# A change to a kernel

A Trainium2 kernel in Tile for eight cores. Each change is traced through the code before it is run; then its result is given, and at the end why.

## The inputs

From the reference program:

~~~python
kernel_name = 'mk_seq_postln_d1_jaxref_r4_d491ce'
~~~

The reference program's inputs, by name, type and shape, before any split over the cores:

~~~text
L0_attn_x: bfloat16 [2, 2048, 256]
L0_attn_Wq_w: bfloat16 [256, 256]
L0_attn_Wq_b: bfloat16 [256]
L0_attn_Wk_w: bfloat16 [256, 256]
L0_attn_Wk_b: bfloat16 [256]
L0_attn_Wv_w: bfloat16 [256, 256]
L0_attn_Wv_b: bfloat16 [256]
L0_attn_convq_w: bfloat16 [256, 256, 3]
L0_attn_convq_b: bfloat16 [256]
L0_attn_convk_w: bfloat16 [256, 256, 3]
L0_attn_convk_b: bfloat16 [256]
L0_attn_qproj_w: bfloat16 [256, 512]
L0_attn_qproj_b: bfloat16 [256]
L0_attn_kproj_w: bfloat16 [256, 512]
L0_attn_kproj_b: bfloat16 [256]
L0_attn_tau1_w: bfloat16 [512, 1, 3]
L0_attn_tau1_b: bfloat16 [512]
L0_attn_tau2_w: bfloat16 [16, 512, 1]
L0_attn_tau2_b: bfloat16 [16]
L0_attn_del1_w: bfloat16 [512, 1, 3]
L0_attn_del1_b: bfloat16 [512]
L0_attn_del2_w: bfloat16 [16, 512, 1]
L0_attn_del2_b: bfloat16 [16]
L0_attn_out_w: bfloat16 [256, 256]
L0_attn_out_b: bfloat16 [256]
L0_ffn_weight: bfloat16 [256, 256]
L0_ffn_bias: bfloat16 [256]
L0_ffn_delta_w: bfloat16 [256, 8]
L0_ffn_delta_act: bfloat16 [1]
~~~

## The kernel

This version passes the check below. Parts that the changes do not touch are left out, as marked.

~~~python
from concourse import mybir
import concourse.bass as bass
f32 = mybir.dt.float32
bf16 = mybir.dt.bfloat16
i32 = mybir.dt.int32
ACT = mybir.ActivationFunctionType
ALU = mybir.AluOpType
AX = mybir.AxisListType
L, D = 2048, 256
GROUPS = [list(range(8))]
UQ = 256
NU = 16
# ... lines 13 to 21 left out
        p + "kproj_b": (h,),
    }
def kernel(tc, ins, outs):
    nc = tc.nc
    I = {k.replace("L0_attn_", "").replace("L0_ffn_", "f_"): v for k, v in ins.items()}
    out = outs[0]
    x = I["x"]
    pid = nc.partition_id()
    a_ = nc.snap(pid // 4)
    g_ = nc.snap(pid % 4)
    dr = nc.dram_tensor("gates", [8, 32, 512], bf16)
    with tc.tile_pool(name="sb", bufs=1) as sb, tc.tile_pool(
# ... lines 34 to 42 stand in the diff
        for k, n in enumerate(("tau1_w", "del1_w")):
            (nc.sync, nc.scalar)[k].dma_start(
                out=wd[:, k], in_=I[n].rearrange("(cc p par) one j -> p cc (par one j)", cc=2, p=128)
            )
        x_sb = sb.tile([128, 16, 256], bf16, name="x_sb")
        for q, e in enumerate((nc.sync, nc.scalar, nc.sync, nc.scalar)):
            e.dma_start(
                out=x_sb[:, 4 * q : 4 * q + 4, :],
                in_=x[0, 512 * q : 512 * q + 512, :].rearrange("(n p) c -> p n c", p=128),
            )
        C_sb, W_sb = {}, {}
        P_sb = sb.tile([128, 512], bf16, name="P_sb")
# ... lines 55 to 64 left out
        ident = sb.tile([128, 128], bf16, name="ident")
        zero = sb.tile([128, 512], bf16, name="zero")
        nc.vector.memset(ident[:], 1.0)
        nc.vector.memset(zero[:], 0.0)
        nc.gpsimd.affine_select(
            out=ident[:], in_=ident[:], compare_op=ALU.is_equal, fill=0.0, base=0,
# ... lines 71 to 75 left out
        for k, n in enumerate(("tau1_b", "del1_b")):
            nc.sync.dma_start(
                out=b1[:, 4 * k : 4 * k + 4].rearrange("p (cc par) -> p cc par", cc=2),
                in_=I[n].rearrange("(cc p par) -> p cc par", cc=2, p=128),
# ... lines 80 to 87 left out
        for n, e in (("k", nc.gpsimd), ("q", nc.sync)):
# ... lines 89 to 91 left out
            pb = sb.tile([128, 1], bf16, name="pb_" + n)
            for half in range(2):
                e.dma_start(
                    out=pb[64 * half : 64 * half + 64, :],
# ... lines 96 to 108 left out
        def late_loads():
# ... lines 110 to 122 left out
            nc.sync.dma_start(
                out=xr[:],
                in_=x.rearrange("one (qb g p) c -> (one g) p qb c", g=4, p=128)[bass.ds(g_, 1)].rearrange(
                    "one p qb c -> (one p) qb c"
                ),
            )
        E = mybir.EngineType
        with tc.manual_schedule(engines={E.PE, E.Activation, E.DVE, E.Pool}):
            warm = psO([128, 512])
            def dummies(n, t, first=True):
                for _ in range(n):
                    nc.tensor.matmul(
                        t[:, 256:512], lhsT=zero[:, 0:128], rhs=zero[:, 0:256],
                        start=first, stop=True, skip_group_check=True,
                    )
            gdum = sb.tile([1, 1], bf16, name="gdum")
            nc.scalar.activation(gdum[:], zero[0:1, 0:1], ACT.Gelu)
            dummies(14, warm)
# ... lines 141 to 143 left out
            QX = sb.tile([128, 2, 2048], bf16, name="QX")
            KX = sb.tile([128, 2, 2048], bf16, name="KX")
# ... lines 146 to 150 left out
            cb = {n: sb.tile([128, 1], f32, name="cb_" + n) for n in "qk"}
            for n in "qk":
                nc.vector.memset(cb[n][:], 0.0)
            for b in (32, 96):
                nc.vector.memset(cb["q"][b : b + 16], 1.0)
                nc.vector.memset(cb["q"][b : b + 1], 0.0)
                nc.vector.memset(cb["k"][b : b + 1], 1.0)
            b1f = sb.tile([128, 8], f32, name="b1f")
            nc.gpsimd.tensor_copy(b1f[:], b1[:])
            b2h = sb.tile([32, 1], f32, name="b2h")
            nc.gpsimd.tensor_scalar(b2h[:], b2[:], 0.5, None, op0=ALU.mult)
            sel = sb.tile([128, 4, 2, 2, 128], bf16, name="sel")
            nc.gpsimd.memset(sel[:], 0.0)
            selD = sb.tile([128, 2, 128], bf16, name="selD")
# ... lines 165 to 173 stand in the diff
            nc.gpsimd.memset(selN[:], 0.0)
            VX = sb.tile([128, 16, 4, 32], bf16, name="VX")
            nc.gpsimd.memset(VX[:], 1.0)
            for q4 in range(4):
                hh = q4 // 2
                rows = slice(32 * q4, 32 * q4 + 32)
                for c0, w, off in ((16 * hh, 16, 0), (32 + hh, 1, 16)):
                    nc.gpsimd.affine_select(
                        out=selN[rows, c0 : c0 + w], in_=selN[rows, c0 : c0 + w],
                        compare_op=ALU.not_equal, fill=1.0, base=-off,
                        pattern=[[-1, w]], channel_multiplier=1,
                    )
            dg = sb.tile([128, 18, 128], bf16, name="dg")
            wdf = sb.tile([128, 24], f32, name="wdf")
            nc.vector.tensor_copy(wdf[:], wd[:].rearrange("p a b c -> p (a b c)"))
            def diag(i0, i1):
                for i in range(i0, i1):
# ... lines 191 to 197 stand in the diff
                            pt[:, cc, 128 * n : 128 * n + 128],
                            x_sb[:, 4 * g4 + n, 128 * cc : 128 * cc + 128],
                            ident[:],
                        )
                dst = xT[:, :, 2 + 512 * g4 : 2 + 512 * g4 + 512]
                dummies(2, warm)
                if g4 % 2:
                    nc.scalar.copy(dst, pt[:])
                else:
                    nc.vector.tensor_copy(dst, pt[:])
                    diag(9 if g4 == 0 else 14, 14 if g4 == 0 else 18)
            xo = sb.tile([128, 2, 514], bf16, name="xo")
            nc.vector.tensor_copy(xo[:], xT[:, :, bass.ds(g_ * 512 + 1, 514)])
            gl = sb.tile([128, 8, 512], bf16, name="gl")
            pg = psO([128, 512])
            def conv_pe(i):
                pd = psA([128, 512])
# ... lines 215 to 220 left out
            def conv_ew(i, e):
                acc = sb.tile([128, 512], f32, name="acc%d" % i)
                cc = (i // 2) % 2
                e.tensor_scalar(acc[:], xo[:, cc, 0:512], wdf[:, 3 * i : 3 * i + 1], None, op0=ALU.mult)
                for j in (1, 2):
                    e.scalar_tensor_tensor(
                        acc[:], xo[:, cc, j : j + 512], wdf[:, 3 * i + j : 3 * i + j + 1], acc[:],
                        op0=ALU.mult, op1=ALU.add,
                    )
                return acc
            def gelu(i, t):
                nc.scalar.activation(gl[:, i, :], t[:], ACT.Gelu, bias=b1f[:, i : i + 1])
            def w2(i, first, last):
                nc.tensor.matmul(pg[:], lhsT=W2T[:, i, :], rhs=gl[:, i, :], start=first, stop=last)
            c6 = conv_ew(6, nc.vector)
            PT = sb.tile([128, 4, 128], bf16, name="PT")
            ptP = psB([128, 4, 128], bf16)
            ptW = psB([128, 4, 32], bf16)
# ... lines 239 to 245 stand in the diff
                        for oc in range(2):
                            nc.tensor.matmul(
                                pb_[:, qk, j, :],
                                lhsT=C_sb[n][:, oc, ic * 384 + j : ic * 384 + 384 : 3],
                                rhs=PT[:, 2 + oc, hs],
                                start=(oc == 0), stop=(oc == 1 and j != 1),
                            )
                        if j == 1:
                            nc.tensor.matmul(
                                pb_[:, qk, j, :], lhsT=ident[:], rhs=PT[:, ic, hs], start=False, stop=True
                            )
                nc.vector.tensor_copy(Bh[:, ic], pb_[:])
                nc.vector.tensor_tensor(Bl[:, ic], pb_[:], Bh[:, ic], op=ALU.subtract)
# ... lines 259 to 265 stand in the diff
                        for bt in (Bh, Bl):
                            nc.tensor.matmul(
                                pa_[:, qk, :], lhsT=W_sb[n][:, ic, 128 * cc : 128 * cc + 128],
                                rhs=bt[:, ic, qk].rearrange("p j h -> p (j h)"),
                                start=(k == 0), stop=(k == 3),
                            )
                            k += 1
                nc.scalar.copy(Ah[:, cc].rearrange("p a j h -> p a (j h)"), pa_[:])
                nc.vector.tensor_tensor(
                    Al[:, cc].rearrange("p a j h -> p a (j h)"), pa_[:],
                    Ah[:, cc].rearrange("p a j h -> p a (j h)"), op=ALU.subtract,
# ... lines 277 to 279 left out
            for k in range(4):
                nc.tensor.transpose(ptP[:, k, :], P_sb[:, 128 * k : 128 * k + 128], ident[:])
            nc.scalar.copy(PT[:], ptP[:])
# ... lines 283 to 286 left out
            for i in range(4):
                cc, par = i // 2, i % 2
                nc.tensor.transpose(
                    ptW[:, i, :], Wt2[:, cc * 256 + par : cc * 256 + 256 : 2], ident[0:32, 0:32]
                )
            nc.scalar.copy(W2T[:, 0:4, 0:16], ptW[:, :, 0:16])
            nc.scalar.copy(W2T[:, 4:8, 16:32], ptW[:, :, 16:32])
# ... lines 294 to 298 left out
            for k, i in enumerate((0, 1, 2, 3, 6, 4, 5, 7)):
                w2(i, k == 0, k == 7)
            tg = sb.tile([32, 512], f32, name="tg")
            nc.scalar.activation(tg[:], pg[0:32, :], ACT.Tanh, bias=b2h[:], scale=0.5)
            td = sb.tile([32, 512], bf16, name="td")
            nc.vector.tensor_scalar(td[:], tg[:], scl[:], scl[:], op0=ALU.mult, op1=ALU.add)
# ... lines 305 to 309 left out
            def tbload(c, half, e):
                src = dr[bass.ds(a_ * 4 + c, 1), bass.ds(g_ * 4, 4), 256 * half : 256 * half + 256]
                e.dma_start(
                    out=tb[64 * half : 64 * half + 64, c, :],
                    in_=src.rearrange("one h t -> (one h) t").unsqueeze(1).to_broadcast([4, 16, 256]),
                )
            for half, e in ((0, nc.sync), (1, nc.gpsimd)):
                tbload(0, half, e)
                src = dr.rearrange("(a pr hf) h t -> a hf pr h t", a=2, hf=2)[
                    bass.ds(a_, 1), half, :, bass.ds(g_ * 4 + 16, 4), :
                ]
                e.dma_start(
                    out=dl[64 * half : 64 * half + 4], in_=src.rearrange("one pr h t -> (one h) pr t")
                )
            for c in range(1, 4):
                for half in range(2):
                    tbload(c, half, nc.sync)
            foldA(0)
            foldA(1)
            for s, r0 in ((2, 0), (2, 16), (3, 48), (0, 0), (0, 48), (1, 16)):
                nc.vector.tensor_copy(
                    sel[:, s].rearrange("q a p (hh r) -> q (a p) hh r", hh=2)[:, :, :, r0 : r0 + 16],
                    ident[:].rearrange("q (ap hh d) -> q ap hh d", hh=2, d=16),
                )
            nc.vector.tensor_tensor(
                selD[:].rearrange("q p (hh r) -> q (p hh) r", hh=2)[:, :, 33], ident[:, 0:4], ident[:, 64:68],
                op=ALU.add,
            )
            btot, bed = {}, {}
            def biases(n):
                qk = "qk".index(n)
                bt_, pbias = bqk[n]
                pbz = psB([128, 4])
                for j in range(3):
                    k = 0
                    for ic in range(2):
                        for bt in (Bh, Bl):
                            for half in range(2):
                                nc.tensor.matmul(
                                    pbz[64 * half : 64 * half + 64, j : j + 1], lhsT=bt[:, ic, qk, j, :],
# ... lines 350 to 352 left out
                for oc in range(2):
                    for half in range(2):
                        nc.tensor.matmul(
                            pbz[64 * half : 64 * half + 64, 3:4], lhsT=PT[:, 2 + oc, 64 * qk : 64 * qk + 64],
# ... lines 357 to 362 left out
                nc.vector.tensor_reduce(tot[:], bc[:], axis=AX.X, op=ALU.add)
                btot[n], bed[n] = tot, bc
            hi = {"k": sb.tile([128, 2, 512], bf16, name="hi_k"), "q": sb.tile([128, 4, 256], bf16, name="hi_q")}
            lo = {"k": sb.tile([128, 2, 512], bf16, name="lo_k"), "q": sb.tile([128, 4, 256], bf16, name="lo_q")}
            qp = sb.tile([128, 4, 256], f32, name="qp")
            qf = sb.tile([128, 4, 256], f32, name="qf")
            def project(n, c, pool):
                qk = "qk".index(n)
                w = 512 if n == "k" else 256
                pp = pool([128, w])
                k = 0
                for cc in range(2):
                    for at in (Ah, Al):
                        for j in range(3):
                            for half in range(2):
                                t0 = 2 * w * c + w * half + j + 1
                                nc.tensor.matmul(
                                    pp[64 * half : 64 * half + 64, :], lhsT=at[:, cc, qk, j, :],
                                    rhs=xT[:, cc, t0 : t0 + w], start=(k == 0), stop=(k == 11),
                                )
                            k += 1
                        yield pp
                if c == 0:
                    nc.vector.tensor_tensor(pp[0:64, 0:1], pp[0:64, 0:1], bed[n][0:64, 0:1], op=ALU.subtract)
                elif c == (1 if n == "k" else 3):
                    nc.vector.tensor_tensor(
                        pp[64:128, w - 1 : w], pp[64:128, w - 1 : w], bed[n][64:128, 2:3], op=ALU.subtract
# ... lines 390 to 459 stand in the diff
                    for cc in range(2):
                        t0 = 2 + 128 * (8 * hf + n)
                        nc.tensor.matmul(
# ... lines 463 to 469 stand in the diff
            def owt(ch):
# ... lines 471 to 477 stand in the diff
                pob = psB([128, 256])
                for r in range(2):
                    nc.tensor.matmul(
# ... lines 481 to 487 stand in the diff
            sca = sb.tile([128, 17], f32, name="sca")
            scb = sb.tile([128, 17], f32, name="scb")
            rscb = sb.tile([128, 17], f32, name="rscb")
            wmul = sb.tile([128, 16], f32, name="wmul")
            fwf = sb.tile([128, 512], f32, name="fwf")
            def scales():
                nc.scalar.activation(sca[:, 0:16].rearrange("p (a b) -> p a b", a=2), dw_sb[:], ACT.Tanh, scale=4.0)
                nc.scalar.activation(sca[:, 16:17], da_sb[:], ACT.Tanh, scale=4.0)
                nc.scalar.activation(scb[:], sca[:], ACT.Exp, scale=0.34657359027997264)
                nc.scalar.activation(rscb[:], sca[:], ACT.Exp, scale=-0.34657359027997264)
                nc.gpsimd.tensor_scalar(wmul[:], scb[:, 0:16], scb[:, 16:17], None, op0=ALU.mult)
                nc.gpsimd.tensor_copy(fwf[:], fw_sb[:].rearrange("p a b -> p (a b)"))
            def quantise(dst, src, nb, inv_extra, mul_extra, e, sfx):
                am = wk.tile([128, nb], f32, name="am" + sfx)
                s3 = src.rearrange("p (b k) -> p b k", k=32)
                nc.vector.tensor_reduce(am[:], s3, axis=AX.X, op=ALU.max, apply_absolute_value=True)
                e.tensor_scalar(am[:], am[:], 1e-30, None, op0=ALU.max)
                yield 2
                pw = wk.tile([128, nb], f32, name="pw" + sfx)
                nc.vector.tensor_scalar(
                    pw[:].bitcast(i32), am[:].bitcast(i32), 0x7F800000, None, op0=ALU.bitwise_and
                )
                yield 1
                iv = wk.tile([128, nb], f32, name="iv" + sfx)
                nc.vector.reciprocal(iv[:], pw[:])
                if len(inv_extra.shape) == 2 and inv_extra.shape[1] == 1:
                    e.tensor_scalar(iv[:], iv[:], inv_extra, 4.0, op0=ALU.mult, op1=ALU.mult)
                else:
                    e.tensor_tensor(iv[:], iv[:], inv_extra, op=ALU.mult)
                    e.tensor_scalar(iv[:], iv[:], 4.0, None, op0=ALU.mult)
                xs = wk.tile([128, nb * 32], f32, name="xs" + sfx)
                e.tensor_tensor(
                    xs[:].rearrange("p (b k) -> p b k", k=32), s3,
                    iv[:].unsqueeze(2).to_broadcast([128, nb, 32]), op=ALU.mult,
                )
                e.tensor_scalar(xs[:], xs[:], 6.0, -6.0, op0=ALU.min, op1=ALU.max)
                if mul_extra is not None:
                    e.tensor_tensor(pw[:], pw[:], mul_extra, op=ALU.mult)
                e.tensor_scalar(pw[:], pw[:], 0.25, None, op0=ALU.mult)
                yield 4
                mg = wk.tile([128, nb * 32], f32, name="mg" + sfx)
                nc.vector.tensor_scalar(
                    mg[:].bitcast(i32), xs[:].bitcast(i32), 0x7F800000, None, op0=ALU.bitwise_and
                )
                e.tensor_scalar(mg[:], mg[:], 1.0, 6291456.0, op0=ALU.max, op1=ALU.mult)
                e.tensor_tensor(xs[:], xs[:], mg[:], op=ALU.add)
                e.tensor_tensor(xs[:], xs[:], mg[:], op=ALU.subtract)
                e.tensor_tensor(
                    dst.rearrange("p (b k) -> p b k", k=32), xs[:].rearrange("p (b k) -> p b k", k=32),
                    pw[:].unsqueeze(2).to_broadcast([128, nb, 32]), op=ALU.mult,
                )
            fwq = sb.tile([128, 2, 256], bf16, name="fwq")
            fwT = sb.tile([128, 2, 256], bf16, name="fwT")
            wq = quantise(
                fwq[:].rearrange("p a b -> p (a b)"), fwf[:], 16, rscb[:, 0:16], wmul[:], nc.gpsimd, "w"
            )
            def fwt(dc):
# ... lines 545 to 625 stand in the diff
                qs, p = divmod(u, 2)
                qb, h = divmod(qs, 2)
                if p == 0 and h == 0:
                    snd[qb] = wk.tile([128, 8, 64], bf16, name="snd")
                pn = psB([128, 2, 34])
                for t in range(2):
                    nc.tensor.matmul(
                        pn[:, t, :], lhsT=Osb["sb", u][:, 128 * t : 128 * t + 128], rhs=selN[:],
                        start=True, stop=True,
# ... lines 635 to 641 stand in the diff
                    rl[:].unsqueeze(3).to_broadcast([128, 2, 2, 16]), op=ALU.mult,
                )
                if p == 1:
                    (nc.vector if u == 15 else nc.gpsimd).tensor_copy(
                        snd[qb][:, 4 + 2 * h : 4 + 2 * h + 2, :], snd[qb][:, 2 * h : 2 * h + 2, :]
                    )
            def ln_stats(y, sfx):
                st = wk.tile([128, 6], f32, name="st" + sfx)
                nc.vector.bn_stats(st[:], y)
                yield 1
                ag = wk.tile([128, 2], f32, name="ag" + sfx)
                nc.vector.bn_aggr(ag[:], st[:])
                rs = wk.tile([128, 1], f32, name="rs" + sfx)
                nc.gpsimd.tensor_scalar(rs[:], ag[:, 1:2], 1e-5, None, op0=ALU.add)
# ... lines 656 to 662 stand in the diff
                    inc = c_.remote_dma_broadcast_einops(
                        rc[:], snd[qb][:], remote_sem=rv, rearrange="R p S t -> S p R t"
                    )
                    c_.wait_inc(rv, inc, acquire=[rc[:]])
                own = wk.tile([128, 256], bf16, name="own")
                e.tensor_copy(
                    own[:].rearrange("p (r c) -> p r c", r=4), rc[:, bass.ds(a_ * 4, 4), :]
                )
                yield 6
                pt_ = psB([128, 2, 128], bf16)
# ... lines 673 to 679 stand in the diff
                    nc.tensor.matmul(ph[:], lhsT=oT[:, ch, :], rhs=owT[:, ch, :], start=(ch == 0), stop=(ch == 1))
                y = wk.tile([128, 256], f32, name="y")
                nc.vector.tensor_tensor(y[:], ph[:], xres[:, qb], op=ALU.add)
                yield 1
                ag, rs = yield from ln_stats(y[:], "a")
                y1 = wk.tile([128, 256], f32, name="y1")
                e.tensor_scalar(y1[:], y[:], ag[:, 0:1], rs[:], op0=ALU.subtract, op1=ALU.mult)
                yield 4
                xq = wk.tile([128, 256], bf16, name="xq")
                yield from quantise(xq[:], y1[:], 8, rscb[:, 16:17], None, e, "a")
                yb = wk.tile([128, 256], f32, name="yb")
                nc.gpsimd.tensor_tensor(yb[:], y1[:], fb_sb[:], op=ALU.add)
                yield 6
                pt_ = psB([128, 2, 128], bf16)
# ... lines 694 to 700 stand in the diff
                    nc.tensor.matmul(pz[:], lhsT=xqT[:, dc, :], rhs=fwT[:, dc, :], start=(dc == 0), stop=(dc == 1))
                z = wk.tile([128, 256], f32, name="z")
                nc.vector.tensor_tensor(z[:], pz[:], yb[:], op=ALU.add)
                yield 1
                ag, rs = yield from ln_stats(z[:], "b")
                zo = wk.tile([128, 256], bf16, name="zo")
                e.tensor_scalar(zo[:], z[:], ag[:, 0:1], rs[:], op0=ALU.subtract, op1=ALU.mult)
                ev = wk.tile([128, 8, 256], bf16, name="ev")
                with tc.collective(replica_groups=GROUPS, shared_outs=[ev[:]], sems=1) as c_:
                    (rv,) = c_.sems
                    inc = c_.remote_dma_broadcast_einops(ev[:], zo[:], remote_sem=rv, repeat="R p f -> S p R f")
                    c_.wait_inc(rv, inc, acquire=[ev[:]])
                for b in range(2):
                    (nc.sync, nc.scalar)[b if qb == 3 else 0].dma_start(
                        out=out[b, 512 * qb : 512 * qb + 512, :].rearrange("(g p) c -> p g c", p=128),
                        in_=ev[:, 4 * b : 4 * b + 4, :],
                    )
            todo = {}
            def at(step, f, *args):
                todo.setdefault(step, []).append((f, args))
            def chain(step, gen):
                n = next(gen, None)
                while n == 0:
# ... lines 724 to 801 stand in the diff
~~~

## The check

Each version is built for the chip and then run in the instruction-level simulator with its race detector on. The run must end, and the outputs must be finite and agree with the reference within bounds. A version can fail by a data race, a semaphore race, a deadlock, NaN or inf, wrong values, a read of memory that it has not written, or a refusal by the build. The simulator fills memory that was never written with NaN and refuses most reads of bytes that still belong to an earlier tile. Tile gives a tile its slot at its first write; tiles of one tag take their slots in the order in which the code first writes them, while other ready work may be reordered; a deadlock over slots is found when the kernel is built.

## Change 1, to the kernel above

~~~diff
--- before.py
+++ after.py
@@ -34,9 +34,9 @@
         name="wk", bufs=2
     ) as wk, tc.tile_pool(name="ps", bufs=1, space=bass.MemoryType.PSUM) as ps:
         def psA(shape, dt=f32):
-            return ps.tile(shape, dt, name="psA", tag="A", bufs=2)
+            return ps.tile(shape, dt, name="psA", tag="A", bufs=3)
         def psB(shape, dt=f32):
-            return ps.tile(shape, dt, name="psB", tag="B", bufs=3)
+            return ps.tile(shape, dt, name="psB", tag="B", bufs=1)
         def psO(shape, dt=f32):
             return ps.tile(shape, dt, name="psO", tag="O", bufs=1)
         wd = sb.tile([128, 2, 2, 6], bf16, name="wd")
@@ -165,9 +165,11 @@
             nc.gpsimd.memset(selD[:], 0.0)
             dl = sb.tile([128, 2, 512], bf16, name="dl")
             nc.gpsimd.memset(dl[:], 0.0)
-            mneg = [sb.tile([128, 2, 128], bf16, name="mneg%d" % i) for i in range(2)]
-            for t in mneg:
-                nc.gpsimd.memset(t[:], 0.0)
+            mneg = sb.tile([128, 2, 128], bf16, name="mneg")
+            nc.gpsimd.memset(mneg[:], 0.0)
+            selC = sb.tile([1, 128], bf16, name="selC")
+            nc.vector.memset(selC[:], 0.0)
+            nc.vector.memset(selC[:, 32:128:64], -1.0)
             mhalf = sb.tile([128, 1], f32, name="mhalf")
             nc.gpsimd.memset(mhalf[:], -0.5)
             selN = sb.tile([128, 34], bf16, name="selN")
@@ -191,7 +193,7 @@
                     nc.vector.tensor_scalar(dg[:, i, :], ident[:], wdf[:, i : i + 1], None, op0=ALU.mult)
             diag(0, 9)
             for g4 in range(4):
-                pt = psB([128, 2, 512], bf16)
+                pt = psA([128, 2, 512], bf16)
                 for n in range(4):
                     for cc in range(2):
                         nc.tensor.transpose(
@@ -239,7 +241,7 @@
             Bh = sb.tile([128, 2, 2, 3, 64], bf16, name="Bh")
             Bl = sb.tile([128, 2, 2, 3, 64], bf16, name="Bl")
             def foldB(ic):
-                pb_ = psB([128, 2, 3, 64])
+                pb_ = psA([128, 2, 3, 64])
                 for qk, n in enumerate(("q", "k")):
                     hs = slice(64 * qk, 64 * qk + 64)
                     for j in range(3):
@@ -259,7 +261,7 @@
             Ah = sb.tile([128, 2, 2, 3, 64], bf16, name="Ah")
             Al = sb.tile([128, 2, 2, 3, 64], bf16, name="Al")
             def foldA(cc):
-                pa_ = psB([128, 2, 192])
+                pa_ = psA([128, 2, 192])
                 for qk, n in enumerate(("q", "k")):
                     k = 0
                     for ic in range(2):
@@ -390,70 +392,138 @@
                     )
                 if n == "k":
                     nc.scalar.activation(hi["k"][:, c], pp[:], ACT.Identity, bias=btot["k"][:])
-                    yield pp
                     nc.vector.scalar_tensor_tensor(
                         lo["k"][:, c], pp[:], btot["k"][:], hi["k"][:, c], op0=ALU.add, op1=ALU.subtract
                     )
                 else:
-                    nc.scalar.activation(qp[:, c], pp[:], ACT.Identity, bias=btot["q"][:])
-            def krep(pair, p, half_ev):
-                pk = [psB([128, 512]) for _ in range(2)]
+                    nc.vector.tensor_scalar(qp[:, c], pp[:], btot["q"][:], None, op0=ALU.add)
+            def krep(pair, p):
+                pk = psA([128, 2, 512])
                 for m, (w, t) in enumerate(((sel[:, 2, :, p, :], hi["k"]), (sel[:, 3, :, p, :], lo["k"]), (None, dl))):
                     for half in range(2):
                         hb = slice(64 * half, 64 * half + 64)
                         nc.tensor.matmul(
-                            pk[half][:],
+                            pk[:, half, :],
                             lhsT=selD[hb, p, :] if w is None else w[hb, half, :], rhs=t[hb, pair],
                             start=(m == 0), stop=(m == 2),
                         )
                 for half in range(2):
                     dst = KX[:, p, 1024 * pair + 512 * half : 1024 * pair + 512 * half + 512]
-                    src = pk[half][:]
-                    if half == half_ev:
-                        nc.vector.tensor_scalar(dst, src, cb["k"][:], None, op0=ALU.add)
+                    if half:
+                        nc.vector.tensor_scalar(dst, pk[:, half, :], cb["k"][:], None, op0=ALU.add)
                     else:
-                        nc.scalar.activation(dst, src, ACT.Identity, bias=cb["k"][:])
-            def qsplit(c, e, src=None):
+                        nc.scalar.activation(dst, pk[:, half, :], ACT.Identity, bias=cb["k"][:])
+            def qsplit(c, e, ehi):
                 e.tensor_tensor(qf[:, c], qp[:, c], tb[:, c], op=ALU.mult)
-                nc.scalar.copy(hi["q"][:, c], qf[:, c])
+                (ehi.copy if ehi is nc.scalar else ehi.tensor_copy)(hi["q"][:, c], qf[:, c])
                 e.tensor_tensor(lo["q"][:, c], qf[:, c], hi["q"][:, c], op=ALU.subtract)
-            def qrep(c, ps_=(0, 1)):
-                for p in ps_:
-                    pq = psB([128, 2, 256])
+            km = sb.tile([128, 2], bf16, name="km")
+            cbq, unsafe = {}, {}
+            def kmax(c):
+                nc.vector.tensor_reduce(
+                    km[:, c : c + 1], hi["k"][:, c], axis=AX.X, op=ALU.max, apply_absolute_value=True
+                )
+            def bound(c):
+                mq = wk.tile([128, 2], bf16, name="mq")
+                nc.vector.tensor_reduce(
+                    mq[:, 1:2], hi["q"][:, c], axis=AX.X, op=ALU.max, apply_absolute_value=True
+                )
+                nc.vector.tensor_reduce(mq[:, 0:1], km[:], axis=AX.X, op=ALU.max)
+                yield 1
+                pm = psB([128, 512])
+                for n in range(2):
+                    nc.tensor.matmul(
+                        pm[0:1, 128 * n : 128 * n + 128], lhsT=mq[:, n : n + 1], rhs=ident[:], start=True, stop=True
+                    )
+                r1 = wk.tile([1, 2, 64], f32, name="r1")
+                nc.vector.tensor_reduce(
+                    r1[:], pm[0:1, 0:256].rearrange("o (n f e) -> o n e f", n=2, f=2), axis=AX.X, op=ALU.max
+                )
+                r2 = wk.tile([1, 64], f32, name="r2")
+                nc.vector.tensor_tensor(r2[:], r1[:, 0], r1[:, 1], op=ALU.mult)
+                r3 = wk.tile([1, 4], f32, name="r3")
+                nc.vector.tensor_reduce(r3[:], r2[:].rearrange("o (h d) -> o h d", h=4), axis=AX.X, op=ALU.add)
+                r4 = wk.tile([1, 1], f32, name="r4")
+                nc.vector.tensor_reduce(r4[:], r3[:], axis=AX.X, op=ALU.max)
+                cc = wk.tile([1, 1], bf16, name="cc")
+                nc.vector.tensor_scalar(cc[:], r4[:], 1.03, 1.0, op0=ALU.mult, op1=ALU.add)
+                fl = sb.tile([1, 1], i32, name="fl%d" % c)
+                nc.vector.tensor_scalar(fl[:], cc[:], 40.0, None, op0=ALU.is_gt)
+                unsafe[c] = fl
+                yield 1
+                pm = psB([128, 1])
+                nc.tensor.matmul(pm[:], lhsT=selC[:], rhs=cc[:], start=True, stop=True)
+                cbq[c] = sb.tile([128, 1], f32, name="cbq%d" % c)
+                nc.vector.tensor_tensor(cbq[c][:], cb["q"][:], pm[:], op=ALU.add)
+            def qrep(c, both):
+                pq = psA([128, 2, 2, 256])
+                for p in range(2):
                     for half in range(2):
                         for m, t in enumerate((hi, lo)):
                             nc.tensor.matmul(
-                                pq[:, half], lhsT=sel[:, m, half, p, :], rhs=t["q"][:, c],
+                                pq[:, p, half], lhsT=sel[:, m, half, p, :], rhs=t["q"][:, c],
                                 start=(m == 0), stop=(m == 1),
                             )
-                    nc.scalar.activation(
-                        QX[:, p, 512 * c : 512 * c + 512].rearrange("q (a b) -> q a b", a=2), pq[:],
-                        ACT.Identity, bias=cb["q"][:],
-                    )
+                for p in range(2):
+                    dst = QX[:, p, 512 * c : 512 * c + 512].rearrange("q (a b) -> q a b", a=2)
+                    if both and p == 0:
+                        nc.scalar.activation(dst, pq[:, p], ACT.Identity, bias=cbq[c][:])
+                    else:
+                        nc.vector.tensor_scalar(dst, pq[:, p], cbq[c][:], None, op0=ALU.add)
+            def exact(c):
+                q0 = 512 * c
+                for r in (32, 96):
+                    nc.vector.memset(QX[r : r + 1, :, q0 : q0 + 512], 0.0)
+                for qq in range(2 * 2):
+                    p, qs = divmod(qq, 2)
+                    mx = wk.tile([128, 2, 2, 4], f32, name="mx")
+                    for qt in range(2):
+                        t0 = q0 + 256 * qs + 128 * qt
+                        for hh in range(2):
+                            b = 64 * hh
+                            for kh in range(4):
+                                tl = psB([128, 512])
+                                nc.tensor.matmul(
+                                    tl[:], lhsT=QX[b : b + 64, p, t0 : t0 + 128],
+                                    rhs=KX[b : b + 64, p, 512 * kh : 512 * kh + 512], start=True, stop=True,
+                                )
+                                nc.vector.tensor_reduce(mx[:, qt, hh, kh : kh + 1], tl[:], axis=AX.X, op=ALU.max)
+                    nc.vector.tensor_reduce(mneg[:, :, 32:128:64], mx[:], axis=AX.X, op=ALU.max, negate=True)
+                    pm = psB([128, 256])
+                    for qt in range(2):
+                        nc.tensor.matmul(
+                            pm[:, 128 * qt : 128 * qt + 128], lhsT=mneg[:, qt, :], rhs=ident[:], start=True, stop=True
+                        )
+                    for r in (32, 96):
+                        nc.vector.tensor_copy(QX[r : r + 1, p, q0 + 256 * qs : q0 + 256 * qs + 256], pm[r : r + 1, :])
+            def guard(c):
+                v = nc.values_load(unsafe[c][:], engines=[E.PE, E.DVE], min_val=0, max_val=1)
+                with tc.If(v != 0):
+                    exact(c)
             def drain(g):
                 for _ in g:
                     pass
             biases("k")
             biases("q")
             drain(project("q", 0, psA))
-            k0 = project("k", 0, psA)
-            for _ in range(4):
-                next(k0)
-            qsplit(0, nc.vector)
-            next(k0)
-            drain(k0)
-            k1 = project("k", 1, psO)
-            next(k1)
-            qrep(0, (0,))
-            krep(0, 0, 1)
-            next(k1)
+            drain(project("k", 0, psA))
+            qsplit(0, nc.vector, nc.scalar)
+            krep(0, 0)
+            kmax(0)
+            drain(project("k", 1, psA))
+            kmax(1)
+            bd = bound(0)
+            next(bd)
+            krep(0, 1)
+            next(bd)
+            krep(1, 0)
             late_loads()
             WvT = sb.tile([128, 2, 64], bf16, name="WvT")
             def wvt():
                 pt = psB([128, 2, 64], bf16)
                 for cc in range(2):
                     nc.tensor.transpose(pt[:, cc, :], Wv_sb[:, 128 * cc : 128 * cc + 128], ident[0:64, 0:64])
-                nc.scalar.copy(WvT[:], pt[:])
+                nc.vector.tensor_copy(WvT[:], pt[:])
             def vproj(hf):
                 pv = psB([128, 8, 64])
                 for n in range(8):
@@ -463,7 +533,7 @@
                             pv[:, n, :], lhsT=xT[:, cc, t0 : t0 + 128], rhs=WvT[:, cc, :],
                             start=(cc == 0), stop=(cc == 1),
                         )
-                nc.scalar.copy(
+                nc.vector.tensor_copy(
                     VX[:, 8 * hf : 8 * hf + 8, :, 0:16], pv[:].rearrange("p n (h d) -> p n h d", h=4)
                 )
             owT = sb.tile([128, 2, 256], bf16, name="owT")
@@ -471,7 +541,7 @@
                 pt = psB([128, 2, 128], bf16)
                 for oc in range(2):
                     nc.tensor.transpose(pt[:, oc, :], ow_sb[:, oc, 128 * ch : 128 * ch + 128], ident[:])
-                nc.scalar.copy(owT[:, ch, :].rearrange("p (a b) -> p a b", a=2), pt[:])
+                nc.vector.tensor_copy(owT[:, ch, :].rearrange("p (a b) -> p a b", a=2), pt[:])
             obf = sb.tile([128, 256], f32, name="obf")
             xres = sb.tile([128, 4, 256], f32, name="xres")
             def resid():
@@ -481,7 +551,7 @@
                         pob[:], lhsT=bv_sb[:, r : r + 1].to_broadcast([128, 128]), rhs=owT[:, r, :],
                         start=(r == 0), stop=(r == 1),
                     )
-                nc.scalar.copy(obf[:], pob[:])
+                nc.vector.tensor_copy(obf[:], pob[:])
                 nc.gpsimd.tensor_tensor(obf[:], obf[:], ob_sb[:], op=ALU.add)
                 for qb in range(4):
                     nc.gpsimd.tensor_tensor(xres[:, qb], xr[:, qb], obf[:], op=ALU.add)
@@ -545,81 +615,41 @@
                 pt = psB([128, 2, 128], bf16)
                 for oc in range(2):
                     nc.tensor.transpose(pt[:, oc, :], fwq[:, oc, 128 * dc : 128 * dc + 128], ident[:])
-                nc.scalar.copy(fwT[:, dc, :].rearrange("p (a b) -> p a b", a=2), pt[:])
-            Osb = {}
-            def SA(i, hh):
-                u, qt, kh = order[i]
-                qs, p = divmod(u, 2)
-                if ("mx", u) not in Osb:
-                    Osb["mx", u] = wk.tile([128, 2, 2, 2], f32, name="mx", bufs=3)
-                mx = Osb["mx", u]
-                q0 = UQ * qs + 128 * qt
-                b = 64 * hh
-                tl = psA([128, 1024])
-                for c in range(2):
-                    k0 = 1024 * kh + 512 * c
-                    nc.tensor.matmul(
-                        tl[:, 512 * c : 512 * c + 512], lhsT=QX[b : b + 64, p, q0 : q0 + 128],
-                        rhs=KX[b : b + 64, p, k0 : k0 + 512], start=True, stop=True,
-                    )
-                    yield
-                nc.vector.tensor_reduce(mx[:, qt, hh, kh : kh + 1], tl[:], axis=AX.X, op=ALU.max)
-            def mcol(u):
-                nc.vector.tensor_reduce(
-                    mneg[u % 2][:, :, 32:128:64], Osb["mx", u][:], axis=AX.X, op=ALU.max, negate=True
-                )
-            def mpath(u):
+                nc.vector.tensor_copy(fwT[:, dc, :].rearrange("p (a b) -> p a b", a=2), pt[:])
+            Osb, Pt = {}, {}
+            def SB(j):
+                u, s = divmod(j, 8)
                 qs, p = divmod(u, 2)
                 q0 = UQ * qs
-                mn = mneg[u % 2]
-                pm = psB([128, 256])
-                for qt in range(2):
-                    nc.tensor.matmul(
-                        pm[:, 128 * qt : 128 * qt + 128], lhsT=mn[:, qt, :], rhs=ident[:], start=True, stop=True
-                    )
-                for hh in range(2):
-                    r = 64 * hh + 32
-                    nc.scalar.copy(QX[r : r + 1, p, q0 : q0 + UQ], pm[r : r + 1, :])
-            Pt = {}
-            def SB(j, hhs):
-                u, s = divmod(j, 4)
-                qs, p = divmod(u, 2)
-                q0 = UQ * qs
-                for c in range(2):
-                    tl = {hh: psB([128, 2, UQ]) for hh in hhs}
-                    for kk in range(2):
-                        kt = 4 * s + 2 * c + kk
-                        for hh in hhs:
-                            b = 64 * hh
-                            nc.tensor.matmul(
-                                tl[hh][:, kk, :], lhsT=KX[b : b + 64, p, 128 * kt : 128 * kt + 128],
-                                rhs=QX[b : b + 64, p, q0 : q0 + UQ], start=True, stop=True,
-                            )
-                    for hh in hhs:
-                        pt_ = wk.tile([128, 2, UQ], bf16, name="Pt", bufs=16)
-                        nc.scalar.activation(pt_[:], tl[hh][:], ACT.Exp)
-                        Pt[j, c, hh] = pt_
-                    yield
+                tl = psA([128, 2, 2, UQ])
+                for kk in range(2):
+                    kt = 2 * s + kk
+                    for hh in range(2):
+                        b = 64 * hh
+                        nc.tensor.matmul(
+                            tl[:, hh, kk, :], lhsT=KX[b : b + 64, p, 128 * kt : 128 * kt + 128],
+                            rhs=QX[b : b + 64, p, q0 : q0 + UQ], start=True, stop=True,
+                        )
+                Pt[j] = wk.tile([128, 2, 2, UQ], bf16, name="Pt", bufs=8)
+                nc.scalar.activation(Pt[j][:], tl[:], ACT.Exp)
             def PV(j):
-                u, s = divmod(j, 4)
-                qs, p = divmod(u, 2)
+                u, s = divmod(j, 8)
+                p = u % 2
                 if s == 0:
                     Osb["ps", u] = psO([128, 512])
                 po = Osb["ps", u][:, 0:UQ]
-                for c in range(2):
-                    for kk in range(2):
-                        for hh in range(2):
-                            kt = 4 * s + 2 * c + kk
-                            q4 = 2 * hh + kk
-                            nc.tensor.matmul(
-                                po[32 * q4 : 32 * q4 + 32, :], lhsT=VX[:, kt, 2 * p + hh, :],
-                                rhs=Pt[j, c, hh][:, kk, :], start=(kt < 2), stop=(kt >= 14),
-                                skip_group_check=True,
-                            )
-                dummies(2, Osb["ps", u], False)
-                if s == 3:
+                for kk in range(2):
+                    for hh in range(2):
+                        kt = 2 * s + kk
+                        q4 = 2 * hh + kk
+                        nc.tensor.matmul(
+                            po[32 * q4 : 32 * q4 + 32, :], lhsT=VX[:, kt, 2 * p + hh, :],
+                            rhs=Pt[j][:, hh, kk, :], start=(kt < 2), stop=(kt >= 14),
+                            skip_group_check=True,
+                        )
+                if s == 7:
                     ob = wk.tile([128, UQ], bf16, name="Osb", bufs=3)
-                    nc.scalar.copy(ob[:], po)
+                    nc.vector.tensor_copy(ob[:], po)
                     Osb["sb", u] = ob
             snd = {}
             def norm(u):
@@ -635,7 +665,7 @@
                     )
                 rl = wk.tile([128, 2, 2], f32, name="rl")
                 nc.vector.reciprocal(rl[:], pn[:, :, 32:34])
-                yield 1 if u < NU - 2 else 0
+                yield 0
                 nc.vector.tensor_tensor(
                     snd[qb][:, 2 * h : 2 * h + 2, 32 * p : 32 * p + 32].rearrange("q t (h d) -> q t h d", h=2),
                     pn[:, :, 0:32].rearrange("q t (h d) -> q t h d", h=2),
@@ -656,7 +686,7 @@
                 nc.gpsimd.tensor_tensor(rs[:], rs[:], mhalf[:], op=ALU.pow)
                 return ag, rs
             def post(qb):
-                e = nc.vector if qb == 3 else nc.gpsimd
+                e = nc.vector
                 rc = wk.tile([128, 8, 64], bf16, name="rc")
                 with tc.collective(replica_groups=GROUPS, shared_outs=[rc[:]], sems=1) as c_:
                     (rv,) = c_.sems
@@ -673,7 +703,7 @@
                 for ch in range(2):
                     nc.tensor.transpose(pt_[:, ch, :], own[:, 128 * ch : 128 * ch + 128], ident[:])
                 oT = wk.tile([128, 2, 128], bf16, name="oT")
-                nc.scalar.copy(oT[:], pt_[:])
+                nc.vector.tensor_copy(oT[:], pt_[:])
                 yield 2
                 ph = psB([128, 256])
                 for ch in range(2):
@@ -694,7 +724,7 @@
                 for dc in range(2):
                     nc.tensor.transpose(pt_[:, dc, :], xq[:, 128 * dc : 128 * dc + 128], ident[:])
                 xqT = wk.tile([128, 2, 128], bf16, name="xqT")
-                nc.scalar.copy(xqT[:], pt_[:])
+                nc.vector.tensor_copy(xqT[:], pt_[:])
                 yield 2
                 pz = psB([128, 256])
                 for dc in range(2):
@@ -724,78 +754,41 @@
                     n = next(gen, None)
                 if n is not None:
                     at(step + n, chain, step + n, gen)
-            order = [(0, qt, kh) for kh in range(2) for qt in range(2)]
-            order += [(u, qt, kh) for u in range(1, NU) for qt in range(2) for kh in range(2)]
-            final = {u: max(i for i, o in enumerate(order) if o[0] == u) for u in range(NU)}
-            q1 = project("q", 1, psB)
-            q2 = project("q", 2, psB)
-            q3 = project("q", 3, psB)
-            def qproj(h0, g, c):
+            def qproj(h0, c):
+                g = project("q", c, psA)
                 for k in range(5):
                     at(h0 + k, next, g, None)
-                at(h0 + 5, qsplit, c, nc.gpsimd)
-            at(1, next, k1, None)
-            at(2, next, k1, None)
-            at(3, next, k1, None)
-            at(3, next, k1, None)
-            at(3, krep, 1, 0, 1)
-            at(4, qrep, 0, (1,))
-            at(5, krep, 0, 1, -1)
-            at(6, krep, 1, 1, -1)
-            qproj(7, q1, 1)
-            at(8, wvt)
-            at(9, vproj, 0)
-            at(10, vproj, 1)
-            at(16, qrep, 1)
-            qproj(18, q2, 2)
-            at(28, qrep, 2)
-            qproj(42, q3, 3)
-            at(54, qrep, 3)
-            at(31, owt, 0)
-            at(32, owt, 1)
-            at(34, resid)
+                at(h0 + 6, qsplit, c, nc.gpsimd, nc.gpsimd)
+                at(h0 + 12, chain, h0 + 12, bound(c))
+                at(h0 + 17, qrep, c, False)
+            wvt()
+            vproj(0)
+            drain(bd)
+            qrep(0, True)
+            krep(1, 1)
+            guard(0)
+            at(0, vproj, 1)
+            for c in range(1, 4):
+                qproj(32 * c - 26, c)
+                at(32 * c - 1, guard, c)
+            at(28, owt, 0)
+            at(29, owt, 1)
+            at(30, resid)
             at(35, scales)
             at(37, chain, 37, wq)
             at(56, fwt, 0)
             at(57, fwt, 1)
-            nb = 0
-            pv = 0
             h = 0
-            extra = set()
-            issued = {}
-            while pv < 64 or any(k >= h for k in todo):
-                i, hh = divmod(h, 2)
-                work = [SA(i, hh)] if i < 64 else []
-                if h >= 2 * 64 and nb < 128:
-                    if nb % 2:
-                        work.append(SB(nb // 2, (0,)))
-                        issued[nb] = h
-                        nb += 1
-                    else:
-                        work.append(SB(nb // 2, (0, 1)))
-                        issued[nb] = issued[nb + 1] = h
-                        nb += 2
-                else:
-                    for _ in range(3 if h in extra else 1):
-                        if nb < 128 and h >= 2 * final[nb // 8] + 4:
-                            work.append(SB(nb // 2, (1 - nb % 2,)))
-                            issued[nb] = h
-                            nb += 1
-                for _ in range(3):
-                    for w in work:
-                        next(w, None)
-                for u in range(NU):
-                    if h == 2 * final[u] + 2:
-                        mcol(u)
-                    if h == 2 * final[u] + (3 if final[u] < 63 else 2):
-                        mpath(u)
-                if pv < 64 and 2 * pv + 1 < nb and issued[2 * pv + 1] + (1 if i < 64 else 0) < h:
-                    PV(pv)
-                    if pv % 4 == 3:
-                        at(h + 1, lambda s, u: chain(s, norm(u)), h + 1, pv // 4)
-                    if pv % 16 == 15:
-                        at(h + 3, lambda s, q: chain(s, post(q)), h + 3, pv // 16)
-                    pv += 1
+            while h < 131 or any(k >= h for k in todo):
+                if h < 128:
+                    SB(h)
+                if h % 2 and 3 <= h <= 129:
+                    for j in (h - 3, h - 2):
+                        PV(j)
+                        if j % 8 == 7:
+                            at(h + 1, lambda s, u: chain(s, norm(u)), h + 1, j // 8)
+                        if j % 32 == 31:
+                            at(h + 3, lambda s, q: chain(s, post(q)), h + 3, j // 32)
                 for f, args in todo.pop(h, []):
                     f(*args)
                 h += 1
~~~

### Trace

**Step 1. Hunks in order.**
- Pools: tag A goes from 2 to 3 slots, tag B from 3 to 1; O stays at 1.
- `mneg` becomes one tile; `selC` [1,128] is new, zero with -1 at columns 32 and 96.
- The `pt` tiles of the x transposes, `pb_` and `pa_` move from B to A.
- `project("k")` loses a yield; `qp` is now written by DVE.
- `krep` and `qrep` use one two-bank A tile each; `qsplit` gets a chosen engine for `hi`.
- New: `km`, `kmax`, `bound`, `cbq`, `exact`, `guard` (a runtime `tc.If`).
- The prologue is reordered; many copies go from ACT to DVE.
- `SA`, `mcol`, `mpath` go; `SB` and `PV` run in 128 steps of two key tiles; `dummies` leaves `PV`.
- `norm` yields 0; `post` uses DVE throughout; the main loop is rewritten.

**Step 2. PSUM space.** The largest A tile is `[128, 2, 512]` f32 or `[128, 2, 2, 256]` f32, 4096 bytes, two banks. Three slots make 6 banks. The largest B tile is `psB([128, 512])` or `[128, 8, 64]` f32, 2048 bytes, one bank. O is one bank. 6 + 1 + 1 = 8, exactly PSUM.

**Step 3. One B slot: can two B tiles be open at once?** `ptP` and `ptW` are both named early, but a slot is taken at first write. `ptP` is read by `nc.scalar.copy(PT[:], ptP[:])` before `ptW`'s transposes. In `bound`, the first `pm` is last read by the `r1` reduce, before the second yield; the second `pm` is written and read without a yield. `wvt`, `vproj`, `owt`, `resid`, `fwt`, `pt_`, `ph`, `pz` are each read right after their matmuls. `norm` reads `pn` twice around a yield, and `yield 0` makes `chain` resume at once (`while n == 0`). The printed B users never interleave. Part of `biases` is left out, though `pbz` is its only B tile in the printed lines.

**Step 4. Does a held A tile starve SB?** `qproj(6, 1)` advances the generator at steps 6 to 10, so `pp` stays open over SB(7) to SB(10), which write four A tiles. Under fixed rotation, SB(9) would want `pp`'s slot while PE still owes the last matmuls at step 10, a deadlock. Tile allocates from a pool of free slots: SB(7) takes one, SB(8) another, SB(9) the slot that Exp of SB(7) frees, SB(10) the one from SB(8). ACT needs nothing from `pp` to do those Exps. Two slots suffice; no cycle.

**Step 5. Bank and row-tile rules.** In `SB`, `tl[:, hh, kk, :]` puts hh=0 (rows 0–63) in bank 0 and hh=1 (rows 64–127) in bank 1; each bank holds two 256-column results, each with start and stop. The Trainium skill's PSUM page says that different row tiles may not access one bank together; here they have separate banks. `krep` likewise: `pk[:, half, :]` with rows `hb`, one bank per half. ACT reads half 0 and DVE half 1, again different banks. In `qrep`, `pq[:, p, half]` shares a bank between halves, but half 0 finishes m=0,1 before half 1's start clears the bits, so no partial sum is lost. In `PV`, quadrant q4 sees start at kt=kk only and stop at kt=14+kk; zero regions are per bank and quadrant.

**Step 6. The bound's arithmetic.** `km[:, c]` is max |k| over 512 tokens per partition for both c; partition is 64·half + 16·head + d. `kmax(0)` and `kmax(1)` both precede `bound(0)`, so both `km` columns are written. `mq` holds kmax and qmax. The two matmuls transpose them to row 0, 128 columns each. The rearrange with n=2, f=2, e=64 reduces over the halves: `r1` [1,2,64]. `r2` is the product, `r3` the sum over 16 per head, `r4` the largest head. This bounds |q·k|; 1.03 and +1 cover the bf16 high-part rounding and leave slack.

The second matmul gives -cc at rows 32 and 96 and 0 elsewhere. `cb["q"]` is 0 at 32 and 96, so `cbq` carries -cc there and the ones at 33 to 47 survive. `cb["k"]` is 1 at 32, so every score is shifted by -cc, which is exact because `cc` is bf16. Softmax ignores a constant shift.

**Step 7. Could the shift underflow?** For `cc` up to 40 the score is at least about -40, so the exponent is about -80 before the delta term: 1.8e-35, still a normal number in f32 and bf16; its reciprocal near 5e34 is finite. The delta row (33) is not in the bound; overflow would need a delta above about 88. The size of `scl` is in left-out lines. Above 40 the flag sends the chunk to `exact`.

**Step 8. The exact path.** It zeroes rows 32 and 96 of QX over 512 columns on both p, then reduces maxima over four key blocks of 512: `mx` [128,2,2,4] to `mneg[:, :, 32:128:64]`, shape [128,2,2]. The rest of `mneg` was zeroed by Pool. The transposed rows 32 and 96 return to QX. Partition starts 32 and 96 are legal, and every written operand is SBUF. `guard(0)` stands after `krep(1, 1)`, so all of KX exists. Only PE and DVE act in it, matching `engines=[E.PE, E.DVE]`. How the builder handles the branch is unseen; Tile is documented to schedule an If as a unit and to make its semaphores.

**Step 9. Operands.** `gpsimd.tensor_copy(hi, qf)` stays in SBUF. `tensor_tensor(cbq, cb, pm)` has one PSUM input. `scalar_tensor_tensor` for `lo` has one PSUM input. bf16 outputs of max reductions were already used for `mneg`, and max accumulates nothing. `fl` is i32 from `is_gt`, 0 or 1, within the declared range.

**Step 10. Loop timing.** Chunk c covers u=4c to 4c+3, so j=32c onwards. For c=1: project at 6–10, `qsplit` 12, `bound` 18, 19, 20, `qrep` 23, `guard` 31, SB(32) at 32. For c=3: 70–74, 76, 82–84, 87, 95, then SB(96). `PV`: h=3 takes j=0,1; h=65 takes 62,63; h=129 takes 126,127, all issued earlier. `vproj(1)` at step 0 precedes kt=8, first used by PV(4) at h=7. Pt has 8 slots and at most about four live. PV(8) waits for DVE's `ob` copy of u=0, which depends only on finished PV work.

**Step 11. Post and weights.** j=31 is consumed at h=33, norm at 34, post at 36; it reaches `fwT` at 36+6+2+1+1+4+2+1+4+6+2=65, after `fwt` at 56 and 57. `wq` ends at 44. `scales` at 35 precedes `rscb`'s read. With `e` as DVE, the `own` copy blocks DVE until peers' data come, but each core's `snd` is written before its wait, so no cross-core circle arises.

**Step 12. SBUF.** Pt is 16×1 KiB before and 8×2 KiB after. The additions are small, the old `mx` and one `mneg` go; the total cannot be formed.

**Step 13. Weighing.** No certain fault was found. The riskiest new access is the runtime branch: QX rows 32 and 96 rewritten inside `tc.If` and read by SB on PE; it is closed by `at(32 * c - 1, guard, c)` before SB(32c) and by Tile's tracking. The next risk is the held A tile, closed by allocation from free slots. The forecast is a pass, with the remaining doubt on the builder's treatment of the branch (a refusal, a semaphore race or a deadlock).

Verdict before the run: it passes the check (chance of passing: 70 in 100).

### Result

The version passed the check.

## Why change 1 passed

A near version deadlocked:

~~~text
concourse.bass_interp.DeadlockException: Deadlock detected!
Tile psB_730 (needed by I-731, InstMatmult from kernel.py::524) is waiting for a slot of tag 'B' of pool 'ps' (bufs=1); all of that tag's slots are held by psB_687.
If the tiles on a line above must be live at the same time, raise bufs= for their tag or give some of them another tag.
Core 0, ins I-732, InstMatmult from kernel.py::524 deadlocked waiting for instruction I-731, InstMatmult from kernel.py::524 to start in instruction I-732
Core 0, ins I-733, InstTensorCopy from kernel.py::525 deadlocked waiting for instruction I-731, InstMatmult from kernel.py::524 to complete in instruction I-733
[cut]
~~~

From that version to this one:

~~~diff
--- before.py
+++ after.py
@@ -452,7 +452,8 @@
                 unsafe[c] = fl
                 yield 1
-                nc.tensor.matmul(pm[:, 300:301], lhsT=selC[:], rhs=cc[:], start=True, stop=True)
+                pm = psB([128, 1])
+                nc.tensor.matmul(pm[:], lhsT=selC[:], rhs=cc[:], start=True, stop=True)
                 cbq[c] = sb.tile([128, 1], f32, name="cbq%d" % c)
-                nc.vector.tensor_tensor(cbq[c][:], cb["q"][:], pm[:, 300:301], op=ALU.add)
+                nc.vector.tensor_tensor(cbq[c][:], cb["q"][:], pm[:], op=ALU.add)
             def qrep(c, both):
                 pq = psA([128, 2, 2, 256])
@@ -665,5 +666,5 @@
                 rl = wk.tile([128, 2, 2], f32, name="rl")
                 nc.vector.reciprocal(rl[:], pn[:, :, 32:34])
-                yield 1 if u < NU - 2 else 0
+                yield 0
                 nc.vector.tensor_tensor(
                     snd[qb][:, 2 * h : 2 * h + 2, 32 * p : 32 * p + 32].rearrange("q t (h d) -> q t h d", h=2),
~~~

The tightest place is tag B, cut by `tag="B", bufs=1`. A B tile must not stay open while the code first writes another B tile if its remaining use stands behind that write, or behind a reader of the new tile, on an in-order queue. That rule fits the message: "all of that tag's slots are held by psB_687".

In the near version, `bound` wrote `pm` before its second yield and used it again after it, through `pm[:, 300:301]`. The prologue suspends `bd` at that yield, runs `wvt()`, and only later calls `drain(bd)`. Counted from the hunk headers, lines 524 and 525 of the near version are `wvt`'s transpose and its copy. So I-731 and I-732 are the two transposes, I-733 is the copy, and psB_730 is `pt`. psB_687 is `bound(0)`'s `pm`: it is the only B tile in the printed lines that is still due to be read there, and the repair to it clears the deadlock. The slot needed `drain(bd)`, which stands behind the transposes on the in-order PE queue.

Here the first `pm` is last read by the `r1` reduce before the yield, and a fresh `pm = psB([128, 1])` is written and read with no yield between.

`yield 0` closes the same hole in `norm`. With the old `yield 1`, `pn` of u=1 would stay open from step 18 to 19, and `bound(1)`'s continuation, queued first at step 19, would write its `pm` before the second read of `pn`. That separate deadlock was not run.

On a chip. No chip run of this version is shown, and a pass in the simulator leaves that open.

The trace in hindsight. The forecast was right, and step 3 decided it: it names both protecting facts, the first `pm` read out before the second yield and `yield 0` resuming at once. It did not follow `bd` across `wvt()` in the prologue, where the near version stuck.

Step 1, "`post` uses DVE throughout", is false: `yb` is still added by `nc.gpsimd.tensor_tensor`, and `rs` stays on gpsimd. Step 8, "every written operand is SBUF", is false: the matmuls in `exact` write `tl` and `pm` in PSUM.

Step 4, "PE still owes the last matmuls at step 10", is false: `project` yields four times, so its last matmuls are issued at step 9, after SB(9), and step 10 only reads `pp` out on DVE. Its argument against fixed rotation still holds, because those matmuls follow SB(9) on PE. The counts in steps 2, 10 and 11 recount correctly. Step 4 rested on slots being taken from a free pool. The pass settles that this version builds, including the `tc.If`. The size of `scl` in step 7 stays on left-out lines.

To carry over. When a PSUM tag is cut to one slot, follow each generator's tile across every yield, and check that no other tile of that tag is first written before its last read, in the prologue as well as in the step table.
